# A change to a kernel

A Trainium2 kernel in Tile for eight cores. Each change is traced through the code before it is run; then its result is given, and at the end why.

## The inputs

From the reference program:

~~~python
kernel_name = 'mk_xattn_ffn_d1_seqx_r4_bb3742'
~~~

The reference program's inputs, by name, type and shape, before any split over the cores:

~~~text
x: bfloat16 [4, 512, 512]
ctx_512: bfloat16 [4, 512, 128]
L0_xattn_W0: bfloat16 [8, 128, 64]
L0_xattn_a_self0: bfloat16 [8, 64]
L0_xattn_a_neigh0: bfloat16 [8, 64]
L0_xattn_b0: bfloat16 [8, 64]
L0_xattn_W1: bfloat16 [8, 512, 64]
L0_xattn_a_self1: bfloat16 [8, 64]
L0_xattn_a_neigh1: bfloat16 [8, 64]
L0_xattn_b1: bfloat16 [8, 64]
L0_ffn_gate_w: bfloat16 [16, 512]
L0_ffn_expert_up_w: bfloat16 [16, 704, 512]
L0_ffn_expert_down_w: bfloat16 [16, 512, 352]
L0_ffn_shared_up_w: bfloat16 [1408, 512]
L0_ffn_shared_down_w: bfloat16 [512, 704]
~~~

## The kernel

This version passes the check below. Parts that the changes do not touch are left out, as marked.

~~~python
import concourse.bass as bass
import concourse.tile as tile
from concourse import mybir
from concourse.masks import make_identity
from contextlib import ExitStack
from concourse.libnrt import PhysicalAddress, get_dma_mask_from_physical, logical_to_physical_core_id
F32 = mybir.dt.float32
BF = mybir.dt.bfloat16
I32 = mybir.dt.int32
U32 = mybir.dt.uint32
ACT = mybir.ActivationFunctionType
ALU = mybir.AluOpType
AX = mybir.AxisListType
GROUPS = [4, 4, 4, 2, 1, 1]
# ... lines 15 to 19 left out
def kernel(tc, ins, outs):
    nc = tc.nc
    x = ins["x"]
    ctx = ins["ctx_512"]
    out = outs[0]
    V = nc.vector
    S = nc.scalar
    T = nc.tensor
    with ExitStack() as es:
        cpool = es.enter_context(tc.sbuf_pool(name="const", bufs=1))
        wpool = es.enter_context(tc.sbuf_pool(name="wts", bufs=1))
        ppool = es.enter_context(tc.sbuf_pool(name="persist", bufs=1))
        psA = es.enter_context(tc.psum_pool(name="psA", bufs=1))
# ... lines 33 to 43 stand in the diff
        xt = gpool.tile([128, 4, 512], BF, name="xt")
        for t in range(4):
            nc.scalar.dma_start(out=xt[:, t, :], in_=x[0, t * 128:(t + 1) * 128, :])
        ctxn = gpool.tile([128, 4, 128], BF, name="ctxn")
        nc.sync.dma_start(out=ctxn[:], in_=ctx[0].rearrange("(c p) f -> p c f", p=128))
        w0 = gpool.tile([128, 8, 64], BF, name="w0")
        nc.sync.dma_start(out=w0[:], in_=ins["L0_xattn_W0"].rearrange("h f o -> f h o"))
        bb = gpool.tile([1, 2, 512], BF, name="bb")
        nc.sync.dma_start(out=bb[:, 0], in_=ins["L0_xattn_b0"].rearrange("h o -> (h o)").unsqueeze(0))
        nc.sync.dma_start(out=bb[:, 1], in_=ins["L0_xattn_b1"].rearrange("h o -> (h o)").unsqueeze(0))
        gwn = gpool.tile([16, 512], BF, name="gwn")
# ... lines 55 to 64 stand in the diff
        nc.sync.dma_start(out=xo[:], in_=x[0, bass.ds(offs, 256), :].rearrange("(t p) d -> p t d", p=128))
        offpe = (nc.tensor.partition_id() % 2) * 256
        su = wpool.tile([128, 4, 1408], BF, name="su")
        sd = wpool.tile([128, 6, 512], BF, name="sd")
        nc.sync.dma_start_transpose(out=su[:], in_=ins["L0_ffn_shared_up_w"][:, :])
        for i in range(2):
            nc.sync.dma_start_transpose(out=sd[:, 3 * i:3 * i + 2, :], in_=ins["L0_ffn_shared_down_w"][:, 352 * i:352 * i + 256])
            nc.sync.dma_start_transpose(out=sd[:, 3 * i + 2:3 * i + 3, :], in_=ins["L0_ffn_shared_down_w"][:, 352 * i + 224:352 * i + 352])
        eus, eds, where = [], [], []
        uw, dw = ins["L0_ffn_expert_up_w"], ins["L0_ffn_expert_down_w"]
        def load_group(pool, gi):
            e0 = sum(GROUPS[:gi])
            k = GROUPS[gi]
            eu = pool.tile([128, 4, k * 704], BF, name=f"eu{gi}")
            ed = pool.tile([128, 3, k * 512], BF, name=f"ed{gi}")
            nc.sync.dma_start_transpose(out=eu[:], in_=uw[e0:e0 + k].rearrange("e h d -> (e h) d"))
            dv = dw[e0:e0 + k].rearrange("e d h -> (e d) h")
            nc.sync.dma_start_transpose(out=ed[:, 0:2, :], in_=dv[:, 0:256])
            nc.sync.dma_start_transpose(out=ed[:, 2:3, :], in_=dv[:, 224:352])
            eus.append(eu)
            eds.append(ed)
            where.extend((gi, j) for j in range(k))
        for gi in range(2):
            load_group(wpool, gi)
        zz = cpool.tile([128, 512], BF, name="zz")
        nc.gpsimd.memset(zz[:], 0.0)
        ident = cpool.tile([128, 128], BF, name="ident")
# ... lines 92 to 99 stand in the diff
        nc.gpsimd.affine_select(out=triu[:], in_=ones[:], pattern=[[1, 128]], compare_op=ALU.is_gt,
                                fill=0.0, base=0, channel_multiplier=-1)
        iota1 = cpool.tile([128, 256], BF, name="iota1")
        nc.gpsimd.iota(iota1[:], [[1, 256]], base=1, channel_multiplier=0, allow_small_or_imprecise_dtypes=True)
        iota16 = cpool.tile([128, 16], F32, name="iota16")
        nc.gpsimd.iota(iota16[:], [[1, 16]], base=0, channel_multiplier=0, allow_small_or_imprecise_dtypes=True)
        m32 = cpool.tile([128, 1], F32, name="m32")
        nc.gpsimd.memset(m32[:], 1.0)
        nc.gpsimd.memset(m32[0:32], 0.0)
        low = cpool.tile([128, 4, 4], F32, name="low")
        nc.gpsimd.memset(low[:], 1.0)
        nc.gpsimd.affine_select(out=low[:], in_=low[:], pattern=[[1, 4], [-1, 4]], compare_op=ALU.is_gt,
                                fill=0.0, base=0, channel_multiplier=0)
        y = ppool.tile([128, 2, 512], F32, name="y")
        xn = ppool.tile([128, 2, 512], BF, name="xn")
        xnT = ppool.tile([128, 4, 256], BF, name="xnT")
        posm = ppool.tile([128, 2, 16], F32, name="posm")
        cw = ppool.tile([128, 2, 16], F32, name="cw")
        ci = ppool.tile([1, 2, 16], I32, name="ci")
        sgu = [ppool.tile([128, 3, 2, 256], BF, name=f"sgu{k}") for k in range(2)]
        xgs = [ppool.tile([128, 4, 256], BF, name=f"xg{k}") for k in range(2)]
# ... lines 121 to 399 stand in the diff
            ms = tpool.tile([128, 2, 16], F32, name="ms")
            V.tensor_tensor(out=ms[:].rearrange("p t (g k) -> p (t g) k", g=4), in0=rank[:].unsqueeze(2).to_broadcast([128, 8, 4]),
                            in1=v[:].rearrange("p t (g k) -> p (t g) k", g=4), op=ALU.add)
            em = tpool.tile([128, 2, 8], F32, name="em")
            ei = tpool.tile([128, 2, 8], U32, name="ei")
            for t in range(2):
                V.max(out=em[:, t], in_=ms[:, t])
            for t in range(2):
                V.max_index(out=ei[:, t], in_max=em[:, t], in_values=ms[:, t])
            eif = tpool.tile([128, 2, 4], F32, name="eif")
            V.tensor_copy(eif[:], ei[:, :, 0:4])
# ... lines 411 to 445 stand in the diff
                V.memset(eps[:], 1e-5)
                Mb = sp.tile([128, 512], F32, name="Mb")
                ee = sp.tile([128, 512], F32, name="ee")
                e2 = sp.tile([128, 512], F32, name="e2")
                al = sp.tile([128, 512], BF, name="al")
                alT = sp.tile([128, 4, 128], BF, name="alT")
                aB = sp.tile([128, 2, 512], BF, name="aB")
                at = sp.tile([128, 2, 4, 8], F32, name="at")
                atT = sp.tile([8, 512], F32, name="atT")
                srow = sp.tile([8, 8, 128], F32, name="srow")
                V.memset(srow[:], 1.0)
                nc.gpsimd.affine_select(out=srow[:], in_=srow[:], pattern=[[-1, 8], [0, 128]], compare_op=ALU.is_equal,
                                        fill=0.0, base=0, channel_multiplier=1)
                st = sp.tile([128, 6], F32, name="st_s")
                ms4 = sp.tile([128, 4, 2], F32, name="ms4")
                small = sp.tile([128, 4], F32, name="small")
                r1 = sp.tile([128, 64], F32, name="r1")
# ... lines 463 to 469 stand in the diff
                S.activation(out=ms4[:, :, 1], in_=ms4[:, :, 1], func=ACT.Sqrt, bias=eps[:])
                V.reciprocal(ms4[:, :, 1], ms4[:, :, 1])
                feat, xT = oh, ohT
                pa, pb, pc = U[0][:].rearrange("p a b -> p (a b)"), U[1][:].rearrange("p a b -> p (a b)"), U[2][:].rearrange("p a b -> p (a b)")
                for l in range(2):
                    for k, nm in enumerate(("self", "neigh")):
                        nc.gpsimd.dma_start(out=aB[:, k], in_=ins[f"L0_xattn_a_{nm}{l}"].rearrange("h o -> (h o)").unsqueeze(0).to_broadcast([128, 512]))
                    with tc.For_i(0, 4) as mc:
                        for c in range(1 if l == 0 else 4):
                            src = ctxn[:, bass.ds(mc, 1), :].rearrange("p a b -> p (a b)") if l == 0 else h[:, bass.ds(mc, 1), c, :].rearrange("p a b -> p (a b)")
# ... lines 480 to 493 left out
                    with tc.For_i(0, 4) as t:
# ... lines 495 to 498 left out
                        with tc.For_i(0, 8) as hd:
# ... lines 500 to 510 left out
                            for c in range(4):
                                T.matmul(pb[:, c * 128:(c + 1) * 128], lhsT=al[:, c * 128:(c + 1) * 128], rhs=ident[:], start=True, stop=True)
                            V.tensor_copy(alT[:].rearrange("p a b -> p (a b)"), pb)
                            po = pc[:, 0:64]
                            T.matmul(po, lhsT=ones[0:1, :], rhs=bb[:, l, bass.ds(hd * 64, 64)], start=True, stop=False)
                            for c in range(4):
                                T.matmul(po, lhsT=alT[:, c, :], rhs=feat[:, c, bass.ds(hd * 64, 64)], start=False, stop=(c == 3))
                            S.activation(out=r1[:], in_=po, func=ACT.Relu, scale=-1.0)
                            S.activation(out=r1[:], in_=r1[:], func=ACT.Exp, scale=-1.0)
                            if l == 0:
                                V.scalar_tensor_tensor(out=h[:, bass.ds(t, 1), :, bass.ds(hd * 16, 16)].rearrange("q a c p -> q (a p) c"),
# ... lines 522 to 556 stand in the diff
            S.activation(out=fa(sg), in_=fa(U[c][:, 0, :]), func=ACT.Silu)
            if c == 2:
                S.activation(out=fa(uc), in_=fa(U[c][:, 1, :]), func=ACT.Copy, scale=m32[:])
# ... lines 560 to 574 stand in the diff
                    T.matmul(acc[t][:], lhsT=a[:, c, t * 128:(t + 1) * 128], rhs=sd[:, 3 * i + c, :],
                             start=(i == 0 and c == 0), stop=False, skip_group_check=True)
        def reg(eng, which, e, idx):
            hi = 512 if which else 256
            _, (r,) = nc.values_load_multi_w_load_instructions(
                ci[0:1, which, e:e + 1], engines=[eng.engine], min_val=1, max_val=hi,
                skip_runtime_bounds_check_because="counts of 256 tokens, clamped to at least 1 where they are made")
# ... lines 582 to 612 left out
        def eup(e, pr):
            n_pe = pr[0]
            n_act = reg(S, 0, e, 2 * e)
            gi, j = where[e]
# ... lines 617 to 627 left out
        def edown(e, a):
            gi, j = where[e]
# ... lines 630 to 636 left out
            S.copy(yy[:, 0], b1[:])
            for c in range(3):
                T.matmul(b2[:].shape_from_register(m_pe), lhsT=a[:, c, 128:256],
                         rhs=w[:, c, j * 512:(j + 1) * 512].shape_from_register(m_pe), start=(c == 0), stop=(c == 2))
            S.activation(out=yy[:, 1].shape_from_register(m_act), in_=b2[:].shape_from_register(m_act), func=ACT.Copy)
            return m_pe
        def scat(e, m_pe, PT):
            yy = yys[e % 2]
            for t in range(2):
# ... lines 646 to 657 stand in the diff
            a = eup(e, pr)
            pr = nxt
            nPT = gather(e + 1, pr) if e < 15 else None
            if late is not None:
                scat(*late)
            if e < 14:
# ... lines 664 to 689 left out
~~~

## The check

Each version is built for the chip and then run in the instruction-level simulator with its race detector on. The run must end, and the outputs must be finite and agree with the reference within bounds. A version can fail by a data race, a semaphore race, a deadlock, NaN or inf, wrong values, a read of memory that it has not written, or a refusal by the build. The simulator fills memory that was never written with NaN and refuses most reads of bytes that still belong to an earlier tile. Tile gives a tile its slot at its first write; tiles of one tag take their slots in the order in which the code first writes them, while other ready work may be reordered; a deadlock over slots is found when the kernel is built.

## Change 1, to the kernel above

~~~diff
--- before.py
+++ after.py
@@ -33,11 +33,7 @@
         acc = [psA.tile([128, 512], F32, name=f"acc{t}") for t in range(2)]
         U = [psA.tile([128, 2, 256], F32, name=f"U{c}") for c in range(3)]
         M = [psA.tile([128, 512], F32, name=f"M{k}") for k in range(3)]
-        gbanks = [u[:].rearrange("p a b -> p (a b)") for u in U] + [m[:] for m in M]
-        gcount = [0]
-        def gbank():
-            gcount[0] += 1
-            return gbanks[(gcount[0] - 1) % 6]
+        fp = es.enter_context(tc.sbuf_pool(name="ffn", bufs=2))
         ges = ExitStack()
         gpool = ges.enter_context(tc.sbuf_pool(name="gat", bufs=1))
         tpool = ges.enter_context(tc.sbuf_pool(name="tmp", bufs=2))
@@ -55,10 +51,10 @@
         nc.sync.dma_start(out=gwn[:], in_=ins["L0_ffn_gate_w"][:, :])
         w1 = gpool.tile([128, 8, 4, 64], BF, name="w1")
         nc.sync.dma_start(out=w1[:], in_=ins["L0_xattn_W1"].rearrange("h (p c) o -> p h c o", c=4))
-        av = gpool.tile([8, 2, 2, 64], BF, name="av")
+        av = gpool.tile([32, 64], BF, name="av")
         for l in range(2):
             for k, nm in enumerate(("self", "neigh")):
-                nc.scalar.dma_start(out=av[:, l, k, :], in_=ins[f"L0_xattn_a_{nm}{l}"][:, :])
+                nc.sync.dma_start(out=av[16 * l + 8 * k:16 * l + 8 * k + 8, :], in_=ins[f"L0_xattn_a_{nm}{l}"][:, :])
         pid = nc.sync.partition_id()
         offs = (pid % 2) * 256
         xo = ppool.tile([128, 2, 512], BF, name="xo")
@@ -92,8 +88,6 @@
         make_identity(nc, ident[:])
         ones = cpool.tile([128, 128], BF, name="ones")
         nc.gpsimd.memset(ones[:], 1.0)
-        onesf = cpool.tile([1, 128], F32, name="onesf")
-        nc.gpsimd.memset(onesf[:], 1.0)
         identf = cpool.tile([128, 128], F32, name="identf")
         nc.gpsimd.tensor_copy(identf[:], ident[:])
         triu = cpool.tile([128, 128], BF, name="triu")
@@ -121,279 +115,283 @@
         Ps = [ppool.tile([128, 2, 256], BF, name=f"P{k}") for k in range(2)]
         yys = [ppool.tile([128, 2, 512], BF, name=f"yy{k}") for k in range(2)]
         for k in range(2):
-            nc.gpsimd.memset(sgu[k][:], 0.0)
-            nc.gpsimd.memset(xgs[k][:], 0.0)
-            nc.gpsimd.memset(Ps[k][:], 0.0)
-            nc.gpsimd.memset(yys[k][:, 1], 0.0)
+            V.memset(sgu[k][:], 0.0)
+            V.memset(xgs[k][:], 0.0)
+            V.memset(Ps[k][:], 0.0)
+            V.memset(yys[k][:, 1], 0.0)
+        onesc = cpool.tile([128, 1], F32, name="onesc")
+        V.memset(onesc[:], 1.0)
+        mhalf = cpool.tile([128, 1], F32, name="mhalf")
+        V.memset(mhalf[:], -0.5)
+        ones32 = gpool.tile([32, 128], F32, name="ones32")
+        V.memset(ones32[:], 1.0)
+        blk = gpool.tile([128, 2, 128], F32, name="blk")
+        V.memset(blk[:], 0.0)
+        V.memset(blk[0:64, 0, :], 1.0)
+        V.memset(blk[64:128, 1, :], 1.0)
+        asel0 = gpool.tile([32, 16], F32, name="asel0")
+        nc.gpsimd.memset(asel0[:], 0.0)
+        for base in (0, -8):
+            nc.gpsimd.affine_select(out=asel0[:].rearrange("p (a l j) -> p a l j", a=2, l=2), in_=asel0[:].rearrange("p (a l j) -> p a l j", a=2, l=2),
+                                    pattern=[[-1, 2], [-16, 2], [-2, 4]], compare_op=ALU.not_equal, fill=1.0, base=base, channel_multiplier=1)
         oh = gpool.tile([128, 4, 512], BF, name="oh")
         ohT = gpool.tile([128, 4, 512], BF, name="ohT")
         zT = gpool.tile([128, 512], BF, name="zT")
         h = gpool.tile([128, 4, 4, 128], BF, name="h")
         gT = gpool.tile([128, 4, 256], BF, name="gT")
-        gw = gpool.tile([128, 4, 16], F32, name="gw")
         gwb = gpool.tile([128, 4, 16], BF, name="gwb")
-        csb = gpool.tile([128, 16], F32, name="csb")
+        mx8 = gpool.tile([128, 4, 8], F32, name="mx8")
+        cnt = gpool.tile([128, 4], F32, name="cnt")
+        rc = gpool.tile([128, 4], F32, name="rc")
+        dg = gpool.tile([128, 4, 128], BF, name="dg")
+        rel = [gpool.tile([128, 512], F32, name=f"rel{t}") for t in range(4)]
+        e1 = [gpool.tile([128, 512], F32, name=f"e1_{t}") for t in range(2)]
+        wsq = gpool.tile([128, 4, 8, 64], BF, name="wsq")
+        w0sq = gpool.tile([128, 512], BF, name="w0sq")
+        asq = gpool.tile([32, 64], F32, name="asq")
+        an = gpool.tile([32, 1], F32, name="an")
+        asel = gpool.tile([32, 16], F32, name="asel")
+        wx = gpool.tile([128, 8], F32, name="wx")
+        aw = gpool.tile([128, 16], F32, name="aw")
+        kk = gpool.tile([128, 1], F32, name="kk")
         junk = gpool.tile([128, 512], BF, name="junk")
-        xm4 = gpool.tile([128, 4], F32, name="xm4")
+        junkv = gpool.tile([128, 512], BF, name="junkv")
         xs2 = gpool.tile([128, 4], F32, name="xs2")
-        ssq = gpool.tile([128, 2, 4], F32, name="ssq")
-        viol = gpool.tile([128, 2], F32, name="viol")
+        Lc = gpool.tile([128, 16], F32, name="Lc")
+        Rc = gpool.tile([128, 16], F32, name="Rc")
+        cm = gpool.tile([128, 16], F32, name="cm")
+        flf = gpool.tile([1, 1], F32, name="flf")
         flag = gpool.tile([1, 1], I32, name="flag")
+        s1 = gpool.tile([128, 2], F32, name="s1")
+        nmean = gpool.tile([128, 2], F32, name="nmean")
+        var2 = gpool.tile([128, 2], F32, name="var2")
+        ve = gpool.tile([128, 2], F32, name="ve")
+        rs = gpool.tile([128, 2], F32, name="rs")
+        G = nc.gpsimd
+        def bank_(x_):
+            return x_[:].rearrange("p a b -> p (a b)") if len(x_.shape) == 3 else x_[:]
         def warm(n):
             for _ in range(n):
                 T.matmul(acc[1][:], lhsT=zz[:, 0:128], rhs=zz[:], start=True, stop=True)
-        def elu_act(ps):
-            r = tpool.tile([128, 512], F32, name="elu_r")
-            S.activation(out=r[:], in_=ps, func=ACT.Relu, scale=-1.0)
-            S.activation(out=r[:], in_=r[:], func=ACT.Exp, scale=-1.0)
-            return r
+        def gate(ap):
+            T.matmul(acc[1][0:1, 0:1], lhsT=ap, rhs=ap, start=True, stop=True)
         ms_ = tc.manual_schedule(engines={mybir.EngineType.PE, mybir.EngineType.Activation, mybir.EngineType.DVE, mybir.EngineType.Pool})
         es.enter_context(ms_)
-        dgs, zps, hps, rel = {}, {}, {}, {}
+        OC = [0, 128, 224]
+        bB = [U[0], U[1], U[0], U[1]]
+        bD = [M[0], M[1], M[2], acc[0]]
         def stA(t):
-            mx = tpool.tile([128, 8], F32, name="mx")
-            V.max(out=mx[:], in_=xt[:, t, :])
-            nc.gpsimd.tensor_copy(xm4[:, t:t + 1], mx[:, 0:1])
-            cnt = tpool.tile([128, 1], F32, name="cnt")
-            V.tensor_scalar(out=oh[:, t, :], in0=xt[:, t, :], scalar1=mx[:, 0:1], scalar2=0.0,
-                            op0=ALU.is_equal, op1=ALU.add, accum_out=cnt[:])
-            rc = tpool.tile([128, 1], F32, name="rc")
-            V.reciprocal(rc[:], cnt[:])
-            dg = tpool.tile([128, 128], BF, name="dg")
-            V.tensor_scalar(out=dg[:], in0=ident[:], scalar1=rc[:], scalar2=None, op0=ALU.mult)
-            dgs[t] = dg
+            V.max(out=mx8[:, t, :], in_=xt[:, t, :])
+            V.tensor_scalar(out=oh[:, t, :], in0=xt[:, t, :], scalar1=mx8[:, t, 0:1], scalar2=0.0,
+                            op0=ALU.is_equal, op1=ALU.add, accum_out=cnt[:, t:t + 1])
+            V.reciprocal(rc[:, t:t + 1], cnt[:, t:t + 1])
+            V.tensor_scalar(out=dg[:, t, :], in0=ident[:], scalar1=rc[:, t:t + 1], scalar2=None, op0=ALU.mult)
         def stB(t):
-            b = gbank()
+            b = bank_(bB[t])
             for c in range(4):
-                T.matmul(b[:, c * 128:(c + 1) * 128], lhsT=oh[:, t, c * 128:(c + 1) * 128], rhs=dgs[t][:], start=True, stop=True)
+                T.matmul(b[:, c * 128:(c + 1) * 128], lhsT=oh[:, t, c * 128:(c + 1) * 128], rhs=dg[:, t, :], start=True, stop=True)
             S.copy(ohT[:, :, t * 128:(t + 1) * 128], b.rearrange("p (a b) -> p a b", a=4))
         def stC(t):
-            b = gbank()
+            b = bank_(U[2])
             for c in range(4):
                 T.matmul(b[:, 0:128], lhsT=ctxn[:, c, :], rhs=ohT[:, c, t * 128:(t + 1) * 128], start=(c == 0), stop=(c == 3))
             V.tensor_copy(zT[:, t * 128:(t + 1) * 128], b[:, 0:128])
+        def elu_act(r, ps):
+            S.activation(out=r[:], in_=ps, func=ACT.Relu, scale=-1.0)
+            S.activation(out=r[:], in_=r[:], func=ACT.Exp, scale=-1.0)
+        def stD0(t):
+            T.matmul(bD[t][:], lhsT=ones[0:1, :], rhs=bb[:, 0], start=True, stop=False)
         def stD(t):
-            b = gbank()
-            T.matmul(b, lhsT=ones[0:1, :], rhs=bb[:, 0], start=True, stop=False)
-            T.matmul(b, lhsT=zT[:, t * 128:(t + 1) * 128], rhs=w0[:].rearrange("p h o -> p (h o)"), start=False, stop=True)
-            rel[t] = (elu_act(b), b)
+            T.matmul(bD[t][:], lhsT=zT[:, t * 128:(t + 1) * 128], rhs=w0[:].rearrange("p h o -> p (h o)"), start=False, stop=True)
+            elu_act(rel[t], bD[t][:])
         def stE(t):
-            r, b = rel[t]
-            V.scalar_tensor_tensor(out=h[:, t].rearrange("q c p -> q p c"), in0=r[:].rearrange("q (p c) -> q p c", c=4),
-                                   scalar=-1.0, in1=b.rearrange("q (p c) -> q p c", c=4), op0=ALU.add, op1=ALU.max)
-        for t in range(4):
+            V.scalar_tensor_tensor(out=h[:, t].rearrange("q c p -> q p c"), in0=rel[t][:].rearrange("q (p c) -> q p c", c=4),
+                                   scalar=-1.0, in1=bD[t][:].rearrange("q (p c) -> q p c", c=4), op0=ALU.add, op1=ALU.max)
+        def sqx(t):
             S.activation(out=junk[:], in_=xt[:, t, :], func=ACT.Square, accum_out=xs2[:, t:t + 1])
-        warm(14)
+        def sqh(c, dve):
+            hc = h[:, c].rearrange("q c p -> q (c p)")
+            if dve:
+                V.scalar_tensor_tensor(out=junkv[:], in0=hc, scalar=1.0, in1=hc, op0=ALU.mult, op1=ALU.mult, accum_out=Rc[:, 12 + c:13 + c])
+            else:
+                S.activation(out=junk[:], in_=hc, func=ACT.Square, accum_out=Rc[:, 12 + c:13 + c])
+        gp = [bank_(U[0]), bank_(U[1])]
+        def agg(c):
+            for f in range(4):
+                T.matmul(gp[f // 2][:, (f % 2) * 256:(f % 2 + 1) * 256], lhsT=h[:, c, f, :], rhs=ohT[:, c, bass.ds(offpe, 256)],
+                         start=(c == 0 and f % 2 == 0), stop=(c == 3), skip_group_check=True)
+        half_ = gpool.tile([128, 4, 256], F32, name="half_")
+        p1 = gpool.tile([128, 4], F32, name="p1")
+        p2 = gpool.tile([128, 4], F32, name="p2")
+        def fold(w_):
+            if w_ == 256:
+                G.tensor_tensor(out=half_[:], in0=xt[:, :, 0:256], in1=xt[:, :, 256:512], op=ALU.add)
+            else:
+                G.tensor_tensor(out=half_[:, :, 0:w_], in0=half_[:, :, 0:w_], in1=half_[:, :, w_:2 * w_], op=ALU.add)
+        def pool_x():
+            fold(256)
+            fold(128)
+            w0f = w0[:].rearrange("p h o -> p (h o)")
+            G.tensor_tensor(out=w0sq[:], in0=w0f, in1=w0f, op=ALU.mult)
+            w1f = w1[:].rearrange("p h c o -> p c h o")
+            for c in range(4):
+                G.tensor_tensor(out=wsq[:, c], in0=w1f[:, c], in1=w1f[:, c], op=ALU.mult)
+            for w_ in (64, 32, 16, 8, 4, 2, 1):
+                fold(w_)
+        def pool_x2():
+            G.tensor_scalar(out=p1[:], in0=half_[:, :, 0], scalar1=1.0 / 512, scalar2=None, op0=ALU.mult)
+            G.tensor_tensor(out=p2[:], in0=mx8[:, :, 0], in1=p1[:], op=ALU.subtract)
+            G.tensor_tensor(out=p1[:], in0=p1[:], in1=p1[:], op=ALU.mult)
+            G.tensor_tensor(out=Lc[:, 0:4], in0=p2[:], in1=p2[:], op=ALU.mult)
+            G.tensor_tensor(out=Lc[:, 4:8], in0=mx8[:, :, 0], in1=mx8[:, :, 0], op=ALU.mult)
+            G.tensor_scalar(out=Rc[:, 4:8], in0=Lc[:, 0:4], scalar1=2.0 ** -14, scalar2=None, op0=ALU.mult)
+            G.tensor_scalar(out=xs2[:], in0=xs2[:], scalar1=1.0001 / 512, scalar2=None, op0=ALU.mult)
+            G.tensor_tensor(out=p1[:], in0=xs2[:], in1=p1[:], op=ALU.subtract)
+            G.tensor_scalar(out=Rc[:, 0:4], in0=p1[:], scalar1=3.7, scalar2=3.7e-5, op0=ALU.mult, op1=ALU.add)
+        bw = bank_(U[2])
+        def norms():
+            for j in range(4):
+                T.matmul(bw[:, 256 + j:257 + j], lhsT=w0sq[:, j * 128:(j + 1) * 128], rhs=ones[:, 0:1], start=True, stop=True, skip_group_check=True)
+            for j in range(4):
+                for c in range(4):
+                    T.matmul(bw[:, 260 + j:261 + j], lhsT=wsq[:, c, 2 * j:2 * j + 2, :].rearrange("p a b -> p (a b)"), rhs=ones[:, 0:1],
+                             start=(c == 0), stop=(c == 3), skip_group_check=True)
+        def norms_b():
+            V.tensor_copy(wx[:], bw[:, 256:264])
+            V.tensor_scalar(out=asel[:], in0=asel0[:], scalar1=an[:], scalar2=None, op0=ALU.mult)
+            T.matmul(bw[:, 300:316], lhsT=ones32[:], rhs=asel[:], start=True, stop=True, skip_group_check=True)
+            for k in range(2):
+                T.matmul(bw[:, 320 + 8 * k:328 + 8 * k], lhsT=blk[:, k, :], rhs=wx[:], start=True, stop=True, skip_group_check=True)
+        def norms_c():
+            V.tensor_copy(aw[:], bw[:, 300:316])
+            V.tensor_tensor(out=aw[:], in0=aw[:], in1=bw[:, 320:336], op=ALU.mult)
+            V.tensor_reduce(out=kk[:], in_=aw[:], axis=AX.X, op=ALU.max)
+            V.reciprocal(kk[:], kk[:])
+            V.tensor_scalar(out=Lc[:, 8:16], in0=kk[:].to_broadcast([128, 8]), scalar1=117000.0, scalar2=None, op0=ALU.mult)
+        def verdict():
+            V.tensor_tensor(out=cm[:], in0=Lc[:], in1=Rc[:], op=ALU.is_lt)
+            T.matmul(bw[0:1, 340:356], lhsT=onesc[:], rhs=cm[:], start=True, stop=True, skip_group_check=True)
+            V.tensor_reduce(out=flf[:], in_=bw[0:1, 340:356], axis=AX.X, op=ALU.max)
+            V.tensor_scalar(out=flag[:], in0=flf[:], scalar1=0.0, scalar2=None, op0=ALU.add)
+        S.activation(out=junk[0:1, 0:1], in_=zz[0:1, 0:1], func=ACT.Exp)
+        for c in range(4):
+            S.activation(out=junk[:, 0:128], in_=ctxn[:, c, :], func=ACT.Square, accum_out=Rc[:, 8 + c:9 + c])
+        pool_x()
+        warm(11)
         stA(0)
+        sqx(0)
         stB(0)
         stA(1)
-        warm(1)
+        warm(2)
+        stD0(0)
         stC(0)
         stB(1)
+        sqx(1)
+        stA(2)
         stD(0)
-        stA(2)
+        warm(2)
+        stD0(1)
         stC(1)
         stB(2)
         stD(1)
-        stE(0)
         stA(3)
+        warm(2)
+        stD0(2)
         stC(2)
         stB(3)
         stD(2)
+        warm(1)
+        stD0(3)
+        stE(0)
+        stC(3)
+        b = bank_(U[2])
+        for c in range(4):
+            T.matmul(b[:, 128 + c * 16:128 + (c + 1) * 16], lhsT=gwn[:, c * 128:(c + 1) * 128], rhs=ident[:16, :16], start=True, stop=True)
+        stD(3)
+        S.activation(out=asq[:], in_=av[:], func=ACT.Square, accum_out=an[:])
+        S.copy(gwb[:].rearrange("p a b -> p (a b)"), b[:, 128:192])
         stE(1)
-        stC(3)
-        b = gbank()
-        for c in range(4):
-            T.matmul(b[:, c * 16:(c + 1) * 16], lhsT=gwn[:, c * 128:(c + 1) * 128], rhs=ident[:16, :16], start=True, stop=True)
-        stD(3)
+        agg(0)
+        agg(1)
         stE(2)
-        S.copy(gw[:].rearrange("p a b -> p (a b)"), b[:, 0:64])
-        S.copy(gwb[:].rearrange("p a b -> p (a b)"), b[:, 0:64])
-        wsq = gpool.tile([128, 8, 4, 64], BF, name="wsq")
-        w0sq = gpool.tile([128, 512], BF, name="w0sq")
-        asq = gpool.tile([8, 2, 128], F32, name="asq")
-        an2 = gpool.tile([8, 2], F32, name="an2")
-        wn2 = gpool.tile([1, 2, 8], F32, name="wn2")
-        kk = gpool.tile([1, 2], F32, name="kk")
-        kb = gpool.tile([128, 2], F32, name="kb")
-        S.activation(out=wsq[:].rearrange("p h c o -> p (h c o)"), in_=w1[:].rearrange("p h c o -> p (h c o)"), func=ACT.Square)
-        S.activation(out=w0sq[:], in_=w0[:].rearrange("p h o -> p (h o)"), func=ACT.Square)
-        S.activation(out=asq[:].rearrange("p l f -> p (l f)"), in_=av[:].rearrange("p l k o -> p (l k o)"), func=ACT.Square)
-        for c in range(4):
-            S.activation(out=junk[:, 0:128], in_=ctxn[:, c, :], func=ACT.Square, accum_out=ssq[:, 0, c:c + 1])
-        bw = [gbank(), gbank()]
-        def norms():
-            T.matmul(bw[0][0:1, :], lhsT=ones[:, 0:1], rhs=w0sq[:], start=True, stop=True)
-            for c in range(4):
-                T.matmul(bw[1][0:1, :].rearrange("p (h o) -> p h o", o=64), lhsT=ones[:, 0:1], rhs=wsq[:, :, c, :], start=(c == 0), stop=(c == 3))
-            for l in range(2):
-                V.tensor_reduce(out=wn2[:, l], in_=bw[l][0:1, :].rearrange("p (h o) -> p h o", o=64), axis=AX.X, op=ALU.add)
-            V.tensor_reduce(out=an2[:], in_=asq[:], axis=AX.X, op=ALU.add)
-        def check1():
-            b = gbank()
-            for l in range(2):
-                T.matmul(b[0:1, 8 * l:8 * l + 8], lhsT=an2[:, l:l + 1], rhs=identf[0:8, 0:8], start=True, stop=True)
-            V.tensor_tensor(out=wn2[:].rearrange("p l h -> p (l h)"), in0=wn2[:].rearrange("p l h -> p (l h)"), in1=b[0:1, 0:16], op=ALU.mult)
-            V.tensor_reduce(out=kk[:], in_=wn2[:], axis=AX.X, op=ALU.max)
-            return b
-        def check1b(b):
-            T.matmul(b[:, 16:18], lhsT=onesf[:], rhs=kk[:], start=True, stop=True)
-            V.tensor_copy(kb[:], b[:, 16:18])
-        def check2():
-            bnd = tpool.tile([128, 2, 4], F32, name="bnd")
-            V.tensor_tensor(out=bnd[:], in0=ssq[:], in1=kb[:].unsqueeze(2).to_broadcast([128, 2, 4]), op=ALU.mult)
-            yield
-            V.tensor_tensor(out=cl[:], in0=cl[:], in1=cr[:], op=ALU.is_lt)
-            yield
-            V.tensor_reduce(out=viol[:, 1:2], in_=bnd[:].rearrange("p l t -> p (l t)"), axis=AX.X, op=ALU.max)
-            yield
-            V.tensor_reduce(out=viol[:, 0:1], in_=cl[:].rearrange("p k t -> p (k t)"), axis=AX.X, op=ALU.add)
-            yield
-            V.tensor_scalar(out=viol[:, 1:2], in0=viol[:, 1:2], scalar1=117000.0, scalar2=viol[:, 0:1], op0=ALU.is_gt, op1=ALU.add)
-            b = gbank()
-            T.matmul(b[0:1, 32:33], lhsT=viol[:, 1:2], rhs=onesc[:], start=True, stop=True)
-            yield
-            yield
-            yield
-            V.tensor_scalar(out=flag[:], in0=b[0:1, 32:33], scalar1=0.0, scalar2=None, op0=ALU.add)
-        onesc = gpool.tile([128, 1], F32, name="onesc")
-        G = nc.gpsimd
-        G.memset(onesc[:], 1.0)
-        p1 = gpool.tile([128, 4], F32, name="p1")
-        p2 = gpool.tile([128, 4], F32, name="p2")
-        cl = gpool.tile([128, 2, 4], F32, name="cl")
-        cr = gpool.tile([128, 2, 4], F32, name="cr")
-        half_ = gpool.tile([128, 4, 256], F32, name="half_")
-        G.tensor_tensor(out=half_[:], in0=xt[:, :, 0:256], in1=xt[:, :, 256:512], op=ALU.add)
-        w_ = 128
-        while w_ >= 1:
-            G.tensor_tensor(out=half_[:, :, 0:w_], in0=half_[:, :, 0:w_], in1=half_[:, :, w_:2 * w_], op=ALU.add)
-            w_ //= 2
-        xs1 = half_[:, :, 0]
-        G.tensor_scalar(out=p1[:], in0=xs1, scalar1=1.0 / 512, scalar2=None, op0=ALU.mult)
-        G.tensor_tensor(out=p2[:], in0=xm4[:], in1=p1[:], op=ALU.subtract)
-        G.tensor_tensor(out=p1[:], in0=p1[:], in1=p1[:], op=ALU.mult)
-        G.tensor_scalar(out=xs2[:], in0=xs2[:], scalar1=1.0001 / 512, scalar2=None, op0=ALU.mult)
-        G.tensor_tensor(out=p1[:], in0=xs2[:], in1=p1[:], op=ALU.subtract)
-        G.tensor_scalar(out=cr[:, 0], in0=p1[:], scalar1=3.7, scalar2=3.7e-5, op0=ALU.mult, op1=ALU.add)
-        G.tensor_tensor(out=cl[:, 0], in0=p2[:], in1=p2[:], op=ALU.mult)
-        G.tensor_tensor(out=cl[:, 1], in0=xm4[:], in1=xm4[:], op=ALU.mult)
-        G.tensor_scalar(out=cr[:, 1], in0=cl[:, 0], scalar1=2.0 ** -14, scalar2=None, op0=ALU.mult)
-        gp = [gbank(), gbank()]
-        for c in range(4):
-            if c == 3:
-                stE(3)
-            for f in range(4):
-                T.matmul(gp[f // 2][:, (f % 2) * 256:(f % 2 + 1) * 256], lhsT=h[:, c, f, :], rhs=ohT[:, c, bass.ds(offpe, 256)],
-                         start=(c == 0 and f % 2 == 0), stop=(c == 3), skip_group_check=True)
-        for f in range(2):
-            (S.copy if f else V.tensor_copy)(gT[:, 2 * f:2 * f + 2, :].rearrange("p a b -> p (a b)"), gp[f])
-        b = gbank()
-        for c in range(4):
-            T.matmul(b[:, 0:16], lhsT=ones[:], rhs=gwb[:, c, :], start=(c == 0), stop=(c == 3))
-        S.copy(csb[:], b[:, 0:16])
-        for c in range(4):
-            S.activation(out=junk[:].rearrange("q (c p) -> q c p", c=4), in_=h[:, c], func=ACT.Square, accum_out=ssq[:, 1, c:c + 1])
+        agg(2)
         norms()
-        bk = check1()
-        ops_ = [gbank(), gbank()]
+        stE(3)
+        sqx(2)
+        sqh(0, False)
+        agg(3)
+        ops_ = [M[2][:], acc[0][:]]
         for t in range(2):
             T.matmul(ops_[t], lhsT=ones[0:1, :], rhs=bb[:, 1], start=True, stop=False)
-        mv = tpool.tile([128, 2, 2], F32, name="mv")
-        ve = tpool.tile([128, 2], F32, name="ve")
-        rs = tpool.tile([128, 2], F32, name="rs")
-        sh = tpool.tile([128, 2], I32, name="sh")
-        q = tpool.tile([128, 2], F32, name="q")
-        u = tpool.tile([128, 2, 2], F32, name="u")
-        nmean = tpool.tile([128, 2], F32, name="nmean")
-        nb = tpool.tile([128, 2], F32, name="nb")
-        v = tpool.tile([128, 2, 16], F32, name="v")
-        rb = gbank()
-        raws = [rb[:, 0:16], rb[:, 16:32]]
-        yTs = []
-        def l1a(t):
+        for t in range(2):
+            for f in range(2):
+                (S.copy if f else V.tensor_copy)(gT[:, 2 * f:2 * f + 2, t * 128:(t + 1) * 128],
+                                                 gp[f].rearrange("p (a b) -> p a b", a=2)[:, :, t * 128:(t + 1) * 128])
+        sqx(3)
+        pool_x2()
+        for t in range(2):
             for f in range(4):
                 T.matmul(ops_[t].rearrange("q (h o) -> q h o", o=64), lhsT=gT[:, f, t * 128:(t + 1) * 128], rhs=w1[:, :, f, :], start=False, stop=(f == 3))
-            r = elu_act(ops_[t])
-            e1 = tpool.tile([128, 512], F32, name="e1")
-            V.scalar_tensor_tensor(out=e1[:], in0=r[:], scalar=-1.0, in1=ops_[t], op0=ALU.add, op1=ALU.max)
-            V.tensor_tensor(out=y[:, t, :], in0=e1[:], in1=xo[:, t, :], op=ALU.add)
-            st = tpool.tile([128, 6], F32, name="st")
-            V.bn_stats(out=st[:], in_=y[:, t, :])
-            V.bn_aggr(out=mv[:, t], in_=st[:])
-        def l1b(t):
-            yp = gbank()
-            for c in range(4):
-                T.transpose(yp[:, c * 128:(c + 1) * 128], y[:, t, c * 128:(c + 1) * 128], identf[:])
-            yT = tpool.tile([128, 4, 128], F32, name="yT")
-            S.copy(yT[:].rearrange("p a b -> p (a b)"), yp)
-            yTs.append(yT)
-        def l1c(t):
-            raw = raws[t]
-            for c in range(4):
-                T.matmul(raw, lhsT=yTs[t][:, c, :], rhs=gw[:, c, :], start=(c == 0), stop=(c == 3))
-        l1a(0)
-        check1b(bk)
-        l1a(1)
-        warm(2)
-        l1b(0)
-        warm(6)
-        l1b(1)
-        l1c(0)
-        warm(3)
-        l1c(1)
-        def newton(fill):
-            V.tensor_scalar(out=nmean[:], in0=mv[:, :, 0], scalar1=-1.0, scalar2=None, op0=ALU.mult)
-            next(fill, None)
-            V.tensor_scalar(out=ve[:], in0=mv[:, :, 1], scalar1=1e-5, scalar2=None, op0=ALU.add)
-            next(fill, None)
-            V.tensor_scalar(out=sh[:], in0=ve[:].bitcast(I32), scalar1=1, scalar2=None, op0=ALU.logical_shift_right)
-            next(fill, None)
-            V.tensor_scalar(out=rs[:].bitcast(I32), in0=sh[:], scalar1=-1.0, scalar2=float(0x5f3759df), op0=ALU.mult, op1=ALU.add)
-            next(fill, None)
-            V.tensor_tensor(out=q[:], in0=rs[:], in1=rs[:], op=ALU.mult)
-            next(fill, None)
-            V.tensor_tensor(out=q[:], in0=q[:], in1=ve[:], op=ALU.mult)
-            next(fill, None)
-            V.scalar_tensor_tensor(out=u[:, :, 0], in0=q[:], scalar=3.0, in1=rs[:], op0=ALU.subtract, op1=ALU.mult)
-            next(fill, None)
-            V.tensor_tensor(out=q[:], in0=u[:, :, 0], in1=u[:, :, 0], op=ALU.mult)
-            next(fill, None)
-            V.tensor_tensor(out=q[:], in0=q[:], in1=ve[:], op=ALU.mult)
-            next(fill, None)
-            V.scalar_tensor_tensor(out=u[:, :, 1], in0=q[:], scalar=12.0, in1=u[:, :, 0], op0=ALU.subtract, op1=ALU.mult)
-            next(fill, None)
-            V.tensor_scalar(out=rs[:], in0=u[:, :, 1], scalar1=0.0625, scalar2=None, op0=ALU.mult)
-            next(fill, None)
-            V.tensor_tensor(out=nb[:], in0=nmean[:], in1=rs[:], op=ALU.mult)
-            next(fill, None)
-            for _ in fill:
-                pass
-        def post(raws):
-            for t in range(2):
-                V.scalar_tensor_tensor(out=v[:, t], in0=csb[:], scalar=nmean[:, t:t + 1], in1=raws[t], op0=ALU.mult, op1=ALU.add)
-            S.activation(out=xn[:, 0, :], in_=y[:, 0, :], func=ACT.Identity, scale=rs[:, 0:1], bias=nb[:, 0:1])
-            V.tensor_scalar(out=xn[:, 1, :], in0=y[:, 1, :], scalar1=rs[:, 1:2], scalar2=nb[:, 1:2], op0=ALU.mult, op1=ALU.add)
+            elu_act(rel[t], ops_[t])
+            if t == 0:
+                norms_b()
+        norms_c()
+        for c in range(1, 4):
+            sqh(c, True)
+        verdict()
+        def out1(t, in0, op0, sc, in1, op1):
+            V.scalar_tensor_tensor(out=y[:, t, :], in0=in0, scalar=sc, in1=in1, op0=op0, op1=op1, accum_out=s1[:, t:t + 1])
+            V.tensor_scalar(out=nmean[:, t:t + 1], in0=s1[:, t:t + 1], scalar1=-1.0 / 512, scalar2=None, op0=ALU.mult)
+        for t in range(2):
+            V.scalar_tensor_tensor(out=e1[t][:], in0=rel[t][:], scalar=-1.0, in1=ops_[t], op0=ALU.add, op1=ALU.max)
+            out1(t, e1[t][:], ALU.mult, 1.0, xo[:, t, :], ALU.add)
+        def finish_norm():
+            for t in range(2):
+                S.activation(out=junk[:], in_=y[:, t, :], func=ACT.Square, bias=nmean[:, t:t + 1], accum_out=var2[:, t:t + 1])
+            S.activation(out=junk[0:1, 0:1], in_=zz[0:1, 0:1], func=ACT.Silu)
+            for t in range(2):
+                gate(nmean[:, t:t + 1])
+                warm(4)
+                G.tensor_scalar(out=ve[:, t:t + 1], in0=var2[:, t:t + 1], scalar1=1.0 / 512, scalar2=1e-5, op0=ALU.mult, op1=ALU.add)
+                G.tensor_tensor(out=rs[:, t:t + 1], in0=ve[:, t:t + 1], in1=mhalf[:], op=ALU.pow)
+                V.tensor_scalar(out=xn[:, t, :], in0=y[:, t, :], scalar1=nmean[:, t:t + 1], scalar2=rs[:, t:t + 1], op0=ALU.add, op1=ALU.mult)
+            gate(var2[:, 1:2])
             warm(3)
             for t in range(2):
-                b = gbank()
+                b = bank_(M[t])
                 for c in range(4):
                     T.matmul(b[:, c * 128:(c + 1) * 128], lhsT=xn[:, t, c * 128:(c + 1) * 128], rhs=ident[:], start=True, stop=True)
-                S.copy(xnT[:, :, t * 128:(t + 1) * 128], b.rearrange("p (a b) -> p a b", a=4))
+                bv = b.rearrange("p (a b) -> p a b", a=4)
+                if t == 0:
+                    S.copy(xnT[:, :, 0:128], bv)
+                else:
+                    S.copy(xnT[:, 0:2, 128:256], bv[:, 0:2])
+                    V.tensor_copy(xnT[:, 2:4, 128:256], bv[:, 2:4])
+        vP = M[2][:, 0:32].rearrange("p (t e) -> p t e", t=2)
+        v = tpool.tile([128, 2, 16], F32, name="v")
+        s = tpool.tile([128, 2, 16], F32, name="s")
+        mask = tpool.tile([128, 2, 16], BF, name="mask")
+        vm = tpool.tile([128, 2], F32, name="vm")
+        def routing():
+            for t in range(2):
+                for c in range(4):
+                    T.matmul(vP[:, t, :], lhsT=xnT[:, c, t * 128:(t + 1) * 128], rhs=gwb[:, c, :], start=(c == 0), stop=(c == 3))
+            V.tensor_copy(v[:], vP)
             gs = tpool.tile([128, 2, 4], F32, name="gs")
             V.tensor_reduce(out=gs[:], in_=v[:].rearrange("p t (g k) -> p t g k", g=4), axis=AX.X, op=ALU.max)
             ga = gs[:].unsqueeze(2).to_broadcast([128, 2, 4, 4])
             gb = gs[:].unsqueeze(3).to_broadcast([128, 2, 4, 4])
             g1 = tpool.tile([128, 2, 4, 4], F32, name="g1")
             g2 = tpool.tile([128, 2, 4, 4], F32, name="g2")
-            vm = tpool.tile([128, 2], F32, name="vm")
+            V.tensor_tensor(out=g2[:], in0=ga, in1=gb, op=ALU.is_ge)
+            V.tensor_reduce(out=vm[:], in_=gs[:], axis=AX.X, op=ALU.max)
+            V.tensor_tensor(out=g1[:], in0=ga, in1=gb, op=ALU.is_gt)
+            V.tensor_tensor(out=g2[:], in0=g2[:], in1=low[:].unsqueeze(1).to_broadcast([128, 2, 4, 4]), op=ALU.mult)
             nm = tpool.tile([128, 2], F32, name="nm")
-            V.tensor_tensor(out=g2[:], in0=ga, in1=gb, op=ALU.is_ge)
-            V.tensor_tensor(out=g1[:], in0=ga, in1=gb, op=ALU.is_gt)
-            V.tensor_reduce(out=vm[:], in_=gs[:], axis=AX.X, op=ALU.max)
-            V.tensor_tensor(out=g2[:], in0=g2[:], in1=low[:].unsqueeze(1).to_broadcast([128, 2, 4, 4]), op=ALU.mult)
-            V.scalar_tensor_tensor(out=nm[:], in0=vm[:], scalar=-1.0, in1=rs[:], op0=ALU.mult, op1=ALU.mult)
+            V.tensor_scalar(out=nm[:], in0=vm[:], scalar1=-0.5, scalar2=None, op0=ALU.mult)
             V.tensor_tensor(out=g1[:], in0=g1[:], in1=g2[:], op=ALU.max)
+            for t in range(2):
+                S.activation(out=s[:, t], in_=v[:, t], func=ACT.Tanh, scale=0.5, bias=nm[:, t:t + 1])
             rank = tpool.tile([128, 8], F32, name="rank")
             V.tensor_reduce(out=rank[:], in_=g1[:].rearrange("p t g k -> p (t g) k"), axis=AX.X, op=ALU.add)
             V.tensor_scalar(out=rank[:], in0=rank[:], scalar1=2.0, scalar2=-1e30, op0=ALU.is_ge, op1=ALU.mult)
@@ -411,35 +409,34 @@
             ohe = tpool.tile([128, 2, 4, 16], F32, name="ohe")
             V.tensor_tensor(out=ohe[:].rearrange("p t k e -> p (t k) e"), in0=iota16[:].unsqueeze(1).to_broadcast([128, 8, 16]),
                             in1=eif[:].rearrange("p t k -> p (t k)").unsqueeze(2).to_broadcast([128, 8, 16]), op=ALU.is_equal)
-            mask = tpool.tile([128, 2, 16], BF, name="mask")
             with nc.allow_low_precision("0/1 values"):
                 V.tensor_reduce(out=mask[:], in_=ohe[:].rearrange("p t k e -> p t e k"), axis=AX.X, op=ALU.add)
-            s = tpool.tile([128, 2, 16], F32, name="s")
+        def slots():
+            pos = M[0][:, 0:32].rearrange("p (t e) -> p t e", t=2)
+            ncp = M[1][0:1, 0:16]
+            T.matmul(pos[:, 0, :], lhsT=triu[:], rhs=mask[:, 0], start=True, stop=True)
+            T.matmul(pos[:, 1, :], lhsT=ones[:], rhs=mask[:, 0], start=True, stop=False)
+            T.matmul(pos[:, 1, :], lhsT=triu[:], rhs=mask[:, 1], start=False, stop=True)
+            for t in range(2):
+                T.matmul(ncp, lhsT=ones[:, 0:1], rhs=mask[:, t], start=(t == 0), stop=(t == 1))
+            V.scalar_tensor_tensor(out=posm[:], in0=pos, scalar=1.0, in1=mask[:], op0=ALU.add, op1=ALU.mult)
+            c2 = tpool.tile([1, 16], F32, name="c2")
+            V.tensor_scalar(out=ci[:, 0], in0=ncp, scalar1=1.0, scalar2=None, op0=ALU.max)
+            V.tensor_scalar(out=c2[:], in0=ncp, scalar1=128.0, scalar2=511.0, op0=ALU.is_gt, op1=ALU.mult)
+            V.tensor_scalar(out=ci[:, 1], in0=c2[:], scalar1=1.0, scalar2=None, op0=ALU.add)
+        def weights():
+            den = tpool.tile([128, 2, 16], F32, name="den")
             Z = tpool.tile([128, 2], F32, name="Z")
-            for t in range(2):
-                S.activation(out=s[:, t], in_=v[:, t], func=ACT.Exp, scale=rs[:, t:t + 1], bias=nm[:, t:t + 1], accum_out=Z[:, t:t + 1])
-            pos = M[2][:, 0:32].rearrange("p (t e) -> p t e", t=2)
-            ncp = M[1][0:1, 0:16]
-            def slots():
-                T.matmul(pos[:, 0, :], lhsT=triu[:], rhs=mask[:, 0], start=True, stop=True)
-                T.matmul(pos[:, 1, :], lhsT=ones[:], rhs=mask[:, 0], start=True, stop=False)
-                T.matmul(pos[:, 1, :], lhsT=triu[:], rhs=mask[:, 1], start=False, stop=True)
-                for t in range(2):
-                    T.matmul(ncp, lhsT=ones[:, 0:1], rhs=mask[:, t], start=(t == 0), stop=(t == 1))
-                V.scalar_tensor_tensor(out=posm[:], in0=pos, scalar=1.0, in1=mask[:], op0=ALU.add, op1=ALU.mult)
-                c2 = tpool.tile([1, 16], F32, name="c2")
-                V.tensor_scalar(out=ci[:, 0], in0=ncp, scalar1=1.0, scalar2=None, op0=ALU.max)
-                V.tensor_scalar(out=c2[:], in0=ncp, scalar1=128.0, scalar2=511.0, op0=ALU.is_gt, op1=ALU.mult)
-                V.tensor_scalar(out=ci[:, 1], in0=c2[:], scalar1=1.0, scalar2=None, op0=ALU.add)
-                wsum = tpool.tile([128, 2], F32, name="wsum")
-                V.tensor_tensor(out=cw[:], in0=s[:], in1=mask[:], op=ALU.mult)
-                V.tensor_reduce(out=wsum[:], in_=cw[:], axis=AX.X, op=ALU.add)
-                V.scalar_tensor_tensor(out=wsum[:], in0=Z[:], scalar=1e-20, in1=wsum[:], op0=ALU.mult, op1=ALU.add)
-                V.reciprocal(wsum[:], wsum[:])
-                V.tensor_tensor(out=cw[:], in0=cw[:], in1=wsum[:].unsqueeze(2).to_broadcast([128, 2, 16]), op=ALU.mult)
-            warm(4)
-            slots()
-        newton(check2())
+            wsum = tpool.tile([128, 2], F32, name="wsum")
+            V.tensor_scalar(out=den[:], in0=s[:], scalar1=-1.0, scalar2=1.0, op0=ALU.mult, op1=ALU.add)
+            V.reciprocal(den[:], den[:])
+            V.scalar_tensor_tensor(out=s[:], in0=s[:], scalar=1.0, in1=den[:], op0=ALU.add, op1=ALU.mult)
+            V.tensor_tensor(out=cw[:], in0=s[:], in1=mask[:], op=ALU.mult)
+            V.tensor_reduce(out=Z[:], in_=s[:], axis=AX.X, op=ALU.add)
+            V.tensor_reduce(out=wsum[:], in_=cw[:], axis=AX.X, op=ALU.add)
+            V.scalar_tensor_tensor(out=wsum[:], in0=Z[:], scalar=1e-20, in1=wsum[:], op0=ALU.mult, op1=ALU.add)
+            V.reciprocal(wsum[:], wsum[:])
+            V.tensor_tensor(out=cw[:], in0=cw[:], in1=wsum[:].unsqueeze(2).to_broadcast([128, 2, 16]), op=ALU.mult)
         def slow():
             with tc.sbuf_pool(name="slow", bufs=1) as sp:
                 eps = sp.tile([128, 1], F32, name="eps")
@@ -463,7 +460,7 @@
                 small8 = sp.tile([128, 8], F32, name="small8")
                 mst = sp.tile([128, 2], F32, name="mst")
                 sr1 = sp.tile([8, 128], F32, name="sr1")
-                hv = h[:].rearrange("q t c p -> q t (c p)")
+                vf = sp.tile([128, 4, 512], F32, name="vf")
                 with tc.For_i(0, 4) as t:
                     V.bn_stats(out=st[:], in_=xt[:, bass.ds(t, 1), :].rearrange("p a b -> p (a b)"))
                     V.bn_aggr(out=ms4[:, bass.ds(t, 1)].rearrange("p a b -> p (a b)"), in_=st[:])
@@ -522,35 +519,21 @@
                                                        in0=r1[:].rearrange("q (p c) -> q p c", c=4), scalar=-1.0,
                                                        in1=po.rearrange("q (p c) -> q p c", c=4), op0=ALU.add, op1=ALU.max)
                             else:
-                                V.scalar_tensor_tensor(out=hv[:, bass.ds(t, 1), bass.ds(hd * 64, 64)].rearrange("q a f -> q (a f)"),
+                                V.scalar_tensor_tensor(out=vf[:, bass.ds(t, 1), bass.ds(hd * 64, 64)].rearrange("q a f -> q (a f)"),
                                                        in0=r1[:], scalar=-1.0, in1=po, op0=ALU.add, op1=ALU.max)
                 offv = (nc.vector.partition_id() % 2) * 2
                 for t in range(2):
-                    V.tensor_tensor(out=y[:, t, :].unsqueeze(1), in0=hv[:, bass.ds(offv + t, 1), :], in1=xo[:, t, :].unsqueeze(1), op=ALU.add)
-                    V.bn_stats(out=st[:], in_=y[:, t, :])
-                    V.bn_aggr(out=mv[:, t], in_=st[:])
-                    yp = (pa, pb)[t]
-                    for c in range(4):
-                        T.transpose(yp[:, c * 128:(c + 1) * 128], y[:, t, c * 128:(c + 1) * 128], identf[:])
-                    S.copy(yTs[t][:].rearrange("p a b -> p (a b)"), yp)
-                for t in range(2):
-                    l1c(t)
-                newton(iter(()))
+                    out1(t, vf[:, bass.ds(offv + t, 1), :].rearrange("q a f -> q (a f)"), ALU.mult, 1.0, xo[:, t, :], ALU.add)
         fl = nc.values_load(flag[0:1, 0:1], engines=[mybir.EngineType.PE, mybir.EngineType.Activation, mybir.EngineType.DVE, mybir.EngineType.Pool, mybir.EngineType.SP],
                             skip_runtime_bounds_check_because="compared with zero only")
         with tc.If(fl > 0):
             slow()
-        post(raws)
-        ges.close()
-        wpool2 = es.enter_context(tc.sbuf_pool(name="wts2", bufs=1, reuse_waits="tile"))
-        for gi in range(2, len(GROUPS)):
-            load_group(wpool2, gi)
-        fp = es.enter_context(tc.sbuf_pool(name="ffn", bufs=2))
+        finish_norm()
+        routing()
         mi = [0]
         def bank():
             mi[0] += 1
             return M[mi[0] % 3]
-        OC = [0, 128, 224]
         def glu(c, a, par, rA=None):
             sg, uc = sgu[par][:, c, 0, :], sgu[par][:, c, 1, :]
             fa = (lambda ap: ap.shape_from_register(rA)) if rA is not None else (lambda ap: ap)
@@ -560,15 +543,13 @@
             else:
                 S.activation(out=fa(uc), in_=fa(U[c][:, 1, :]), func=ACT.Copy)
             V.tensor_tensor(out=a[:, c], in0=sg, in1=uc, op=ALU.mult)
-        def sup(i):
-            a = fp.tile([128, 3, 256], BF, name="a")
-            for c in range(3):
+        def sup(i, a, cs):
+            for c in cs:
                 for gu in range(2):
                     r0 = 352 * i + OC[c] + 704 * gu
                     for d in range(4):
                         T.matmul(U[c][:, gu, :], lhsT=su[:, d, r0:r0 + 128], rhs=xnT[:, d, :], start=(d == 0), stop=(d == 3))
                 glu(c, a, i)
-            return a
         def sdown(i, a):
             for t in range(2):
                 for c in range(3):
@@ -646,12 +627,20 @@
                 T.matmul(acc[t][:], lhsT=PT[:, 0, t * 128:(t + 1) * 128], rhs=yy[:, 0], start=False, stop=False, skip_group_check=True)
                 T.matmul(acc[t][:].shape_from_register(m_pe), lhsT=PT[:, 1, t * 128:(t + 1) * 128],
                          rhs=yy[:, 1].shape_from_register(m_pe), start=False, stop=(e == 15), skip_group_check=True)
-        a0 = sup(0)
+        as_ = [fp.tile([128, 3, 256], BF, name="a") for _ in range(2)]
+        sup(0, as_[0], (0, 1, 2))
+        sup(1, as_[1], (0,))
+        slots()
+        weights()
+        ges.close()
+        wpool2 = es.enter_context(tc.sbuf_pool(name="wts2", bufs=1, reuse_waits="tile"))
+        for gi in range(2, len(GROUPS)):
+            load_group(wpool2, gi)
+        sup(1, as_[1], (1, 2))
         pr = prep(0)
-        a1 = sup(1)
-        sdown(0, a0)
+        sdown(0, as_[0])
         PT = gather(0, pr)
-        sdown(1, a1)
+        sdown(1, as_[1])
         nxt = prep(1)
         late = None
         for e in range(16):
~~~

### Trace

1. Inventory, in diff order.
 - Head: `gbank` goes and `fp` opens before `ges`; PSUM stays acc×2, U×3, M×3.
 - `av` becomes [32,64] and its loads move to the sync queue. `onesf` goes.
 - Memsets move to V. New constants: `mhalf`, `ones32`, `blk`, `asel0`.
 - Temporaries become `gpool` tiles, among them `rel`, `e1`, `dg`, `mx8`.
 - The attention stages get fixed banks, and the fallback test moves to column form in U[2].
 - The normalization becomes sum, Square and pow. Routing reads `xnT`, and Exp becomes Tanh.
 - `slow` gets `vf`. `sup` takes a tile and a chunk list. `ges.close()` and the late loads move into the FFN.

2. PSUM capacity. Two acc, three U and three M tiles of 2 KiB per partition make 8 banks, and no new PSUM tile is added.

3. SBUF during `slow`, where everything is live, in bytes per partition.
 - `wpool`: 11264 + 6144 + 2·(22528 + 12288) = 87040.
 - `ppool`: about 27000. `cpool`: about 3000.
 - `gpool`: loads 13312; oh, ohT, zT, h, gT 15360; rel 8192; e1 4096; wsq 4096; half_ 4096; the rest about 6700. This gives about 55900.
 - `tpool`: about 3400. `slow`: about 25800, including 8192 for `vf`.
 - These make about 202100 of about 212800. `fp` adds 2·1536 for `a`, plus tiles in unprinted lines, so about 7600 is left for those. No overflow follows from the printed lines.
 - After `ges.close()`, `wts2` needs 8 experts, 69632 bytes, on about 117000 plus `fp`. That fits.

4. Stage banks. `stB` for t=0..3 writes U[0], U[1], U[0], U[1], each copied out by `S.copy(ohT...)`. `stC` uses U[2] columns 0:128. `bD` is M[0], M[1], M[2], acc[0]. Does an `stC` or `stB` between `stD0(t)` and `stD(t)` break the open group? `stB` writes U[0] or U[1] and `stC` writes U[2], so neither is in the open bank, and a `first_mm` clears only its own bank. For t=3, `stD0(3)` opens acc[0], and the `gwn` matmuls that follow write U[2] 128:192. The groups survive.

5. `agg`: only c=0, f even has start. For f=0 it clears U[0]; f=1 finds clear bits in columns 256:512 and overwrites; c=1..3 accumulate. The interleaved `norms()` writes U[2]. `agg(2)` follows `stE(2)` and `agg(3)` follows `stE(3)`, so `h[:, c]` is written before each read.

6. `ops_` reuses M[2] and acc[0]. Their last readers are `stE(2)` and `stE(3)`, both traced earlier, so Tile orders the start matmul behind them. `rel[0]` and `rel[1]` are rewritten after `stE(0)` and `stE(1)` read them.

7. Norm columns. Columns 256..259 hold w0 sums and 260..263 hold w1 sums, each group finished before the next starts. `asel0` fills 1 where p = a + 16l + 2j (+8). With `av` row 16l + 8k + head, column a·8 + l·4 + j gets self plus neighbour of head 2j+a. `blk[:, k, :]` sums one half of 128 partitions; half k of w columns 2j..2j+1 is head 2j+k, and output column 8k + 4l + j matches. The later starts at 300 and 320 clear bits but not data, and nothing accumulates afterwards. `aw * bw` has one PSUM input, as VectorE requires.

8. Is each element of `Lc` and `Rc` written before `verdict`? `Lc` 0:8 comes from `pool_x2` and 8:16 from `norms_c`. `Rc` 0:8 comes from `pool_x2`, 8:12 from the ctxn squares, 12 from `sqh(0, False)`, and 13:16 from `sqh(c, True)` for c=1..3. `sqx(0..3)` all precede `pool_x2`. Complete. Taking one maximum over both layers makes the test stricter, which can only select the exact path more often.

9. `sqh` passes `op1=ALU.mult` with `accum_out`. Does the accumulator sum or multiply? The Trainium skill does not say. It feeds only the fallback flag; a product of 512 squares would be zero or large, and either branch of `If` computes `y`. In `out1`, op1 is add, so `s1` is a sum on either reading.

10. Normalization. `nmean` = -s1/512, `var2` accumulates (y+nmean)², and `ve` = var2/512 + 1e-5 is positive, so the -0.5 power is finite. Is `ALU.pow` legal on Pool? The Trainium skill does not say; both operands are [128,1] fp32 in SBUF, so the PSUM ban is respected. In `slow`, `out1` rewrites `y` and `nmean` before `finish_norm` reads them, so removing `newton(iter(()))` leaves nothing stale.

11. Bank sharing at the end of `finish_norm`: S and V read halves of M[1]. Two engines on one bank collide if concurrent, but Tile serializes same-bank pairs within a tensor. The gT copies use S on U[1] and V on U[0].

12. Routing. `vP` in M[2] runs two finished groups, t=0 then t=1, and is last used by `ops_[0]`, read before by `e1[0]`. tanh((v-m)/2) = s gives (1+s)/(1-s) = exp(v-m). Since s ≤ 0, `den` lies in 1..2 and the reciprocal is finite. All 16 terms go into `Z`, as before.

13. Precision. Logits used to come from fp32 `y` times `gw`; now both `xn` and `gwb` are BF. `gwn` was already BF, so `gwb` is the same matrix. Rounding `xn` moves a logit by about 0.1% of its spread, so near ties in `V.max` or the group comparison may pick another expert for a few of 256 tokens. For near ties in `V.max`, those picks have nearly equal weight. Whether that exceeds the bounds cannot be settled from the lines; x arrives by a non-casting DMA as BF, which suggests loose bounds. This remains a risk.

14. Lifetime. `mask`, `s`, `c2`, `den` live in `tpool` within `ges`. `slots()` and `weights()` both come before `ges.close()`; later code uses `posm`, `cw`, `ci` from `ppool`. `wts2` loads over those bytes wait per tile. `fp` sits below `ges` in pool order, so closing is properly nested.

15. Slots of tag `a`: two tiles, two buffers. `as_[0]` is read by `sdown(0)` and `as_[1]` by `sdown(1)`, both before `eup(0)`, where a third `a` could be written. `sup(1, ..., (0,))` rewrites U[0] after `glu` has read it. No cycle.

16. `slots` uses M[0] and M[1], last read by the xnT copies. `prep(0)` comes after `slots`, so `ci` and `posm` are ready. acc[1] was used by `warm` and `gate`, but `sdown` opens it with start on i=0, c=0.

17. Weighing. No race, stale read or slot cycle was found. The riskiest access is the reuse of `ges` bytes by `wts2`, closed by `slots()` and `weights()` standing before `ges.close()` and by tile-wise waits. What remains is bf16 routing and, less, the unprinted part of `fp` and Pool's pow. The forecast is a pass.

Verdict before the run: it passes the check (chance of passing: 75 in 100).

### Result

The version passed the check.

## Why change 1 passed

A near version read memory that it had not written, or went out of bounds:

~~~text
concourse.bass_interp.WorkerFailure: Worker process crashed during simulation: 1 (exit code 1), 2 (exit code 1), 3 (exit code 1), 4 (exit code 1), 5 (exit code 1), 6 (exit code 1), 7 (exit code 1), 8 (exit code 1)
Worker 1 raised RuntimeError: Attempt to read data for sbuf tensor mx8_236 (id: 54) accessed memory that's uninitialized
(The other workers' errors are in this exception's `raised`, and on stderr.)
~~~

From that version to this one:

~~~diff
--- before.py
+++ after.py
@@ -239,4 +239,5 @@
             for w_ in (64, 32, 16, 8, 4, 2, 1):
                 fold(w_)
+        def pool_x2():
             G.tensor_scalar(out=p1[:], in0=half_[:, :, 0], scalar1=1.0 / 512, scalar2=None, op0=ALU.mult)
             G.tensor_tensor(out=p2[:], in0=mx8[:, :, 0], in1=p1[:], op=ALU.subtract)
@@ -328,4 +329,5 @@
                                                  gp[f].rearrange("p (a b) -> p a b", a=2)[:, :, t * 128:(t + 1) * 128])
         sqx(3)
+        pool_x2()
         for t in range(2):
             for f in range(4):
~~~

The risky place is the Pool statistics chain. `pool_x()` is called before `stA(0)`. In the near version its body ran on into `G.tensor_tensor(out=p2[:], in0=mx8[:, :, 0], in1=p1[:], op=ALU.subtract)`. But `mx8` is written only by `V.max(out=mx8[:, t, :], in_=xt[:, t, :])` inside `stA(t)`, called later for t = 0..3. Tile takes a dependency from accesses already traced, so a read written before its writer has nothing to wait for. The message names `mx8_236` as uninitialized, which fits this read.

The added `def pool_x2():` cuts the function there. `pool_x()` keeps the folds of `xt` and the squares of `w0` and `w1`, whose loads are written above it. `pool_x2()` is called after `sqx(3)`, when all four `stA` and all four `sqx` calls have been written, so `mx8` and `xs2` are complete. It still precedes `verdict()`, which reads the `Lc` and `Rc` columns it fills.

In the near version `xs2` would have been read too early as well; the message stops at `mx8`, so that read is not run. The deciding rule, read before write in program order, comes from the code and the message.

On a chip. No chip run of this version is shown, and a pass in the simulator leaves that open.

The trace in hindsight. The forecast was right. Step 8 decided it: it listed the writer of every `Lc` and `Rc` column and noted that "`sqx(0..3)` all precede `pool_x2`". It did not name `mx8`, the buffer in the near message, or follow its four `V.max` writers; step 17 put the riskiest access at the `ges` bytes instead.

The run settles, for the build and simulator, the doubts about `ALU.pow` on Pool in step 10, the bf16 logits in step 13 and the room left for `fp` in step 3. The meaning of `accum_out` with `op1=ALU.mult` in step 9 stays open, since either branch gives `y`. Steps 3 and 13 leaned on unprinted lines and a guess about bounds.

To carry over. When work is hoisted into a helper called early, list every buffer the helper reads and check that each writer's call stands before the helper's call in program order.
